# A change to a kernel

A Trainium2 kernel in raw Bass. Each change is traced through the code before it is run; then its result is given, and at the end why.

## The inputs

From the reference program:

~~~python
kernel_name = 'mk_metaformer_d1_conv_nchw384_r4_bbacc4'
~~~

The reference program's inputs, by name, type and shape:

~~~text
x: float32 [4, 96, 56, 56]
L0_conv_xl: float32 [1]
L0_conv_qkv_w: float32 [288, 96]
L0_conv_proj_w: float32 [96, 96]
L0_conv_proj_b: float32 [96]
L0_ffn_gate_w: float32 [96, 4]
L0_ffn_gate_b: float32 [4]
L0_ffn_w1: float32 [4, 96, 384]
L0_ffn_b1: float32 [4, 384]
L0_ffn_w2: float32 [4, 384, 96]
L0_ffn_b2: float32 [4, 96]
~~~

## The kernel

This version passes the check below. Parts that the changes do not touch are left out, as marked.

~~~python
from contextlib import ExitStack
import numpy as np
import concourse.bass as bass
from concourse import mybir
F32 = mybir.dt.float32
F16 = mybir.dt.float16
I32 = mybir.dt.int32
ALU = mybir.AluOpType
ACT = mybir.ActivationFunctionType
AX = mybir.AxisListType
B, C, H, W = 4, 96, 56, 56
SP = 8
G = H // SP
GP = G + 2
N = G * G
K9 = 3 * GP
CELL = SP * SP
PT = 2 * CELL
T = (N + 1) // 2
TR = G
PAIRS = (G + 1) // 2
TU = 4
# ... lines 23 to 25 left out
TOK = B * IMG
# ... lines 27 to 29 left out
ZONE = 32
GROUPS = HEADS * ZONE // 128
E = 4
# ... lines 33 to 40 left out
XC = CE + 2
NP = GP * GP
XR = C + G
NLOG = K9 + E
# ... lines 45 to 50 stand in the diff
LAST_NORMAL = {3: 3, 6: 4, 9: 5, 12: 6}
SLOTS = (UNITS - 1) * E + 1
RING = 5
ALL = B * SLOTS
def adds_first(b, slot):
    return b + 1 < B and (11 <= slot < (18 if b + 2 < B else SLOTS - 2) or b > 0 and slot in (1, 2))
def own_unit(b, slot):
    return (FIRST_NORMAL if b == 0 else NORMAL if b + 1 < B else LAST_NORMAL).get(slot)
def tokens_of(t):
    return min(PT, IMG - t * PT)
def tiles(u):
    return range(u * TU, min(T, u * TU + TU))
# ... lines 63 to 97 left out
def build(nc, x, xtok, table, inner, cells, near, wqkv, wproj, bproj, projx, gate_w, gate_b, w1, b1, w2, b2, out):
    with ExitStack() as ctx:
        def sb(name, shape, dt=F32):
            return ctx.enter_context(nc.sbuf_tensor(name, shape, dt))
# ... lines 102 to 113 left out
        scrap = sb("scrap", [1, 8])
# ... lines 115 to 129 left out
        xt = sb("xt", [PT, B, T, XC])
# ... lines 131 to 133 left out
        rstd1 = sb("rstd1", [PT, B, T])
        rc = sb("rc", [PT, B, T])
# ... lines 136 to 139 left out
        rstd2 = sb("rstd2", [PT, T])
        mr = sb("mr", [PT, T])
# ... lines 142 to 144 left out
        newtp = sb("newtp", [PT, 2, T])
        seedp = sb("seedp", [PT, T])
        sg = sb("sg", [C, NP])
# ... lines 148 to 154 stand in the diff
        srec = sb("srec", [NP, 2])
        sftT = sb("sftT", [NP, C])
        sfn = sb("sfn", [C, N])
# ... lines 158 to 168 left out
        xs = sb("xs", [PT, T, C])
        x16 = sb("x16", [PT, T, 3, 128], F16)
        xhl = sb("xhl", [128, RING, TU, 3, PT], F16)
        gl = sb("gl", [PT, 2, T, E])
        gs = sb("gs", [PT, 3, T])
        gw = sb("gw", [PT, T, 3 * 7])
# ... lines 175 to 180 stand in the diff
        def super_weight(t):
            return affr[:, t * NP:(t + 1) * NP]
        def scale_affinities(engine, k0, k1):
            wide = affr[:].rearrange("p (k q) -> p k q", k=PAIRS)[:, :, 0:TR * NP].rearrange("p k (j n) -> p k j n", j=TR)
            narrow = aff[:].rearrange("p (k j) n -> p k j n", k=PAIRS)
            scale = affs[:, 2, :].rearrange("p (k j) -> p k j", k=PAIRS)
            lower = min(k1, PAIRS - 1)
            for p0, p1, last, j0, j1, at in ((0, PT, k1, 0, 3, 0), (0, PT, lower, 4, TR, GP), (0, CELL, k1, 3, 4, 0),
                                             (CELL, PT, lower, 3, 4, GP)):
                ins = engine.tensor_tensor(wide[p0:p1, k0:last, j0:j1, at:at + K9], narrow[p0:p1, k0:last, j0:j1, :],
                                           scale[p0:p1, k0:last, j0:j1].unsqueeze(3).to_broadcast(
                                               [p1 - p0, last - k0, j1 - j0, K9]), ALU.mult)
# ... lines 193 to 197 left out
        ps = ctx.enter_context(nc.psum_tensor("ps", [128, 8, BANK], F32))
        names = """
            tab_in small_in gatew_in weights_in w1_in near_in cells_in xa_in0 xa_in1 xa_in2 xa_in3
# ... lines 201 to 207 stand in the diff
            norm1_step norm2_step deviation_step attn_step gate_step last_unit_step""".split()
        S = {n: sem(n) for n in names}
        Y, SIDE = 6, 7
        IDLE = 2
        READER = {"SF": "act", "CEN": "act", "LOG": "dve", "SFT": "dve", "AFT": "act", "SUPT": "act", "QKV": "dve",
                  "SCO": "dve", "PRT": "act", "HEA": "dve", "HET": "act", "PRO": "dve", "PIX": "dve"}
        ROTATE = (SIDE, Y, 5, 4, 3)
        first = ([(0, "SF", k) for k in range(4)] + [(0, "CEN", 0)] + [(0, "LOG", k) for k in range(4)]
                 + [(0, "SFT", 0), (0, "SUPT", 0), (0, "AFT", 0), (0, "QKV", 0), (0, "AFT", 1), (0, "SCO", 0),
                    (0, "AFT", 2), (0, "PRT", 0), (0, "AFT", 3), (0, "HEA", 0), (0, "HET", 0), (0, "PRO", 0),
                    (0, "PRO", 1)] + [(0, "PIX", u) for u in range(UNITS)])
# ... lines 219 to 231 stand in the diff
                 (10, 1): (1, "PRO", 1)}
        EARLY.update({(11 + u, 1): (1, "PIX", u) for u in range(UNITS)})
        TABLE = {**EARLY, (12, 0): (2, "SF", 0), (14, 0): (2, "SF", 1), (16, 0): (2, "SF", 2), (18, 0): (2, "SF", 3),
                 (18, 1): (2, "CEN", 0), (19, 0): (2, "LOG", 0), (20, 0): (2, "LOG", 1), (21, 0): (2, "LOG", 2),
                 (22, 0): (2, "LOG", 3)}
        SHORT = EARLY
        BETWEEN_PRODUCTS = ("SF", "LOG")
        def pixels_over(b):
            return 17
        def unit_slots(b):
            return 17, 19 if b + 2 < B else 20, 23
        def side_at(b, slot, half):
            entry = (TABLE if b + 2 < B else SHORT).get((slot, half))
            if entry is None or b + entry[0] >= B:
                return None
            part, parts = entry[3:5] or (0, 1)
            return (b + entry[0], entry[1], entry[2]), part, parts
# ... lines 249 to 255 stand in the diff
                for half in range(2):
                    if read_at(b, slot, half):
                        visits.append((read_at(b, slot, half), SIDE))
        number = {v: n for n, (v, _) in enumerate(visits)}
        bank_of = {v: bank for v, bank in visits}
        def place(v):
            return ps[:, bank_of[v], :]
        def reader_of(v):
            return "side_" + READER[v[1]]
        def reads_up_to(v):
            return sum(reader_of(u) == reader_of(v) for u, _ in visits[0:number[v] + 1])
        def before_in_bank(v):
            same = [u for u, bank in visits[0:number[v]] if bank == bank_of[v]]
            return same[-1] if same else None
        def last_before_slots(bank):
            return [u for u, where in visits[0:ready_made] if where == bank][-1]
        block = ctx.enter_context(nc.Block())
        def rows_of(b, u):
            return xt[0:min(PT, unit_tokens(u)), b, tiles(u)[0]:tiles(u)[-1] + 1, :]
        def sum_bank(i):
            return SIDE if i == ALL - 2 else Y
        def half_tiles(k):
            return HALF_T[k], HALF_T[k + 1]
# ... lines 279 to 284 left out
        class Steps:
# ... lines 286 to 292 left out
            def link(self, ins):
                self.mark(ins)
                self.settle()
# ... lines 296 to 321 left out
        def _(sp):
            def load_tokens(b):
                for part, t0, t1 in (("a", 0, T // 2), ("b", T // 2, T)):
                    sp.dma_start(xt[:, b, t0:t1, :], xtok[:, b, t0:t1, :]).then_inc(S[f"x{part}_in{b}"], 16)
# ... lines 326 to 333 left out
            sp.wait_ge(S["side_done"], number[(0, "LOG", 3)] + 1)
            load_channels(1)
            load_tokens(3)
            sp.wait_ge(S["weights_set"], 1)
            sp.dma_start(b2_hl[1:2, :], b2_low[:]).then_inc(S["b2_moved"], 16)
            sp.wait_ge(S["w_hi"], 4)
            sp.dma_start(w1_a[C:128, :], w1_a[0:ZONE, :]).then_inc(S["w1_moved"], 16)
            sp.dma_start(w1_b[C:128, :], w1_a[ZONE:2 * ZONE, :]).then_inc(S["w1_moved"], 16)
            for c in range(CH):
                sp.dma_start(w1_c[(c + 1) * ZONE:(c + 2) * ZONE, :, :],
                             w1_a[2 * ZONE:C, :].rearrange("p (e h) -> p e h", e=E)[:, :, c * 128:(c + 1) * 128]
                             ).then_inc(S["w1_moved"], 16)
# ... lines 346 to 355 left out
            def turn_affinities(b):
                sp.wait_ge(S["aff_hi"], 2 * b + 2)
                sp.wait_ge(S["aff_lo"], b + 1)
                sp.wait_ge(S["side_done"], number[(b - 1, "PIX", UNITS - 1)] + 1)
# ... lines 360 to 384 left out
            sp.wait_ge(S["out_stored"], B * UNITS * 16)
        @block.gpsimd
        def _(pool):
# ... lines 388 to 392 left out
            def affinity_weights(b):
                pool.wait_ge(S["affr_ready"], 2 * b + 2)
                pool.wait_ge(S["aff_hi"], 2 * b)
                pool.wait_ge(S["aff_lo"], b)
                pool.tensor_tensor(affn[:], aff[:, 0:T, :], affs[:, 1, 0:T].unsqueeze(2).to_broadcast([PT, T, K9]),
                                   ALU.mult).then_inc(S["aff_ready"], 2)
# ... lines 399 to 402 left out
            def tokens_low(b, r):
                pool.wait_ge(S["xs_ready"], b * G + r + 1)
# ... lines 405 to 414 left out
            def deviation(b):
                pool.wait_ge(S["stats_done"], b)
                rstd = rstd1[:, b, :]
                variance(ps1, st1, momp, 1e-6)
                newton_begin(ps1, rstd, momp[:, 3, :], seedp)
                for _ in range(3):
                    newton_step(ps1, rstd, momp[:, 3, :], newtp)
                ps1.mark(pool.tensor_tensor(xt[:, b, :, CE], momp[:, 3, :], rstd, ALU.mult))
                ps1.mark(pool.tensor_tensor(momp[:, 0, :], st1[:, :, 1], st1[:, :, 4], ALU.add))
                ps1.link(pool.tensor_scalar(rc[:, b, :], rstd, float(C) ** -0.5 / (SP * SP), None, ALU.mult))
                ps1.link(pool.tensor_scalar(xt[:, b, :, CE + 1], momp[:, 0, :], -1.0, None, ALU.mult))
                pool.wait_ge(S["tab_in"], 16)
                pool.wait_ge(S["side_done"], number[(b - 1, "SF", 3)] + 1)
                pool.tensor_tensor(cellw[:], rstd.unsqueeze(2).to_broadcast([PT, T, 2]),
                                   onehot.unsqueeze(1).to_broadcast([PT, T, 2]), ALU.mult
                                   ).then_inc(S["cell_ready"], 1)
            def pixel_deviation(b, k):
                t0, t1 = FIRST_T[k], FIRST_T[k + 1]
                m, rstd = momp[:, :, t0:t1], rstd2[:, t0:t1]
                pool.wait_ge(S["pixels_done"], 2 * (b - 1) + k + 1)
                pool.wait_ge(S["xs_ready"], b * G if k else (b - 1) * G + 2)
                pool.wait_ge(S["gate_shifted"], b)
                ps1.mark(pool.tensor_tensor(m[:, 4, :], st2[:, t0:t1, 1], st2[:, t0:t1, 4], ALU.add))
                variance(ps1, st2[:, t0:t1, :], m, 1e-5)
                newton_begin(ps1, rstd, m[:, 3, :], seedp[:, t0:t1])
                for _ in range(3):
                    newton_step(ps1, rstd, m[:, 3, :], newtp[:, :, t0:t1])
                ps1.link(pool.tensor_tensor(m[:, 4, :], m[:, 4, :], rstd, ALU.mult))
                pool.tensor_scalar(mr[:, t0:t1], m[:, 4, :], -0.5, None, ALU.mult).then_inc(S["norm_ready"], 1)
            deviation(1)
# ... lines 445 to 447 left out
            pool.wait_ge(S["w_hi"], 4)
# ... lines 449 to 451 left out
            pool.tensor_tensor(w1_b[0:C, :], w1_st, w1_a[0:C, :], ALU.subtract).then_inc(S["w1_low"], 1)
            for r in range(2):
                tokens_low(0, r)
# ... lines 455 to 462 stand in the diff
                        if slot == 3:
                            affinity_weights(b + 1)
                        if slot == 5:
# ... lines 466 to 472 left out
                    if b == 0 and slot == 22:
                        deviation(3)
        @block.scalar
        def _(act):
# ... lines 477 to 493 left out
            def split_second_weights():
                act.wait_ge(S["weights_in"], 32)
                act.activation(w2_hi[:].rearrange("p a c -> p (a c)"), w2_st, ACT.Copy, scale=WS
                               ).then_inc(S["w_hi"], 1)
                act.activation(b2_hl[0:1, :], b2_st[:], ACT.Copy, scale=WS).then_inc(S["w_hi"], 1)
            def split_first_weights():
                act.wait_ge(S["w1_taken"], 1)
                act.activation(w1_a[0:C, :], w1_st, ACT.Copy, scale=WS).then_inc(S["w_hi"], 1)
            def scale_weights():
                act.activation(w2_f[:].rearrange("p a c -> p (a c)"), w2_st, ACT.Copy, scale=WS
                               ).then_inc(S["w_hi"], 1)
            def cells_summed(b, k):
                bank = opened((b, "SF", k))
# ... lines 507 to 510 left out
            def cells_centred(b):
                bank = opened((b, "CEN", 0))
                for i in range(3):
                    ins = act.copy(sfw[0:C, :, i * GP:(i + 1) * GP],
                                   bank[0:C, i * GP:(i + G) * GP].rearrange("p (r j) -> p r j", j=GP))
                ins.then_inc(S["side_act"], 1)
            def affinity_exponentials(b, k):
# ... lines 518 to 529 stand in the diff
                    if b == 1:
                        act.wait_ge(S["side_done"], number[(0, "AFT", 3)] + 1)
                    else:
# ... lines 533 to 535 left out
                for zone in (0, 2):
                    act.copy(aff16[:, :, zone * ZONE:zone * ZONE + K9], affn[:]).then_inc(S["aff_hi"], 1)
# ... lines 538 to 548 left out
            def attention_tanh(b):
                act.wait_ge(S["side_dve"], reads_up_to((b, "SCO", 0)))
                act.activation(prob[:], prob[:], ACT.Tanh, scale=0.5 * float(HD) ** -0.5).then_inc(S["prob_tanh"], 1)
                act.wait_ge(S["prob_tanh"], 2 * b - 1)
                act.activation(pden[:], prob[:], ACT.Copy, bias=1.0, scale=-1.0).then_inc(S["prob_tanh"], 1)
            def first_attention():
                act.wait_ge(S["side_dve"], reads_up_to((0, "SCO", 0)))
                act.activation(prob[:], prob[:], ACT.Exp, scale=float(HD) ** -0.5).then_inc(S["prob_ready"], 1)
# ... lines 557 to 574 left out
            def tokens_high(b, r):
                act.wait_ge(S["xs_ready"], b * G + r + 1)
# ... lines 577 to 580 left out
                    act.wait_ge(S["pool_set"], 8)
                rows = slice(tiles(r)[0], tiles(r)[-1] + 1)
                act.copy(x16[:, rows, 0:2, 0:C], xs[:, rows, :].unsqueeze(2).to_broadcast([PT, len(tiles(r)), 2, C])
# ... lines 584 to 591 stand in the diff
                if kind == "SF":
                    cells_summed(b, k)
                elif kind == "CEN":
# ... lines 595 to 605 left out
            def hidden_full(i):
                z = ps[:, CH * (i % 2):CH * (i % 2) + CH, 0:width(i)]
                act.wait_ge(S["z_done"], i + 1)
                if i < 3:
                    act.wait_ge(S["weights_set"], 2)
                    act.wait_ge(S["w1_low"], 1)
                    act.wait_ge(S["w_hi"], 4)
                elif whole(i - 3):
                    act.wait_ge(S["y_done"], i - 2)
                else:
                    act.wait_ge(S["hl_ready"], halved(i - 3))
                act.activation(h32[:, i % 3, :, 0:width(i)], z, ACT.Gelu, scale=1.0 / WS).then_inc(S["h_ready"], 1)
            def hidden_high(i):
                if whole(i):
                    return
                act.wait_ge(S["h_ready"], i + 1)
                if i >= 3:
                    act.wait_ge(S["y_done"], i - 2)
                act.copy(hh[:, i % 3, :, 0:width(i)], h32[:, i % 3, :, 0:width(i)]).then_inc(S["hh_ready"], 1)
# ... lines 625 to 627 left out
            affinity_exponentials(0, 0)
            split_second_weights()
            affinity_exponentials(0, 1)
# ... lines 631 to 640 left out
            heads_turned(0)
            cells_summed(1, 1)
            split_first_weights()
# ... lines 644 to 661 stand in the diff
                    side_read(read_at(b, slot, 1))
                if i + 2 < ALL:
                    hidden_full(i + 2)
                after = divmod(i + 1, SLOTS) + (0,)
                if i + 2 < ALL:
                    hidden_high(i + 2)
                if i + 1 < ALL and read_at(*after):
# ... lines 669 to 681 stand in the diff
                        projected_again(b + 1, slot - 9)
                    if slot - 1 in unit_slots(b):
                        tokens_high(b + 1, unit_slots(b).index(slot - 1))
                    if slot == 23:
                        if b + 2 < B:
                            affinity_exponentials(b + 2, 0)
                            affinity_exponentials(b + 2, 1)
                        gate_exponentials(b + 1)
        @block.vector
        def _(dve):
            n1, n2 = Steps(dve, "norm1_step"), Steps(dve, "norm2_step")
            at, gt = Steps(dve, "attn_step"), Steps(dve, "gate_step")
# ... lines 694 to 699 left out
            def statistics(b, t0, t1):
                if b > 1:
                    dve.wait_ge(S["cell_ready"], b)
                for part, first, last in (("a", 0, T // 2), ("b", T // 2, T)):
                    if t0 < last and t1 > first:
                        dve.wait_ge(S[f"x{part}_in{b}"], 16)
# ... lines 706 to 709 left out
                elif t1 == T:
                    ins.then_inc(S["stats_done"], 1)
            def first_deviation():
# ... lines 713 to 719 left out
                n1.mark(dve.scalar_tensor_tensor(out=xt[:, 0, :, CE + 1], in0=st1[:, :, 1], scalar=-1.0,
                                                 in1=st1[:, :, 4], op0=ALU.mult, op1=ALU.subtract))
                n1.mark(dve.tensor_scalar(rc[:, 0, :], rstd, float(C) ** -0.5 / (SP * SP), None, ALU.mult))
                n1.settle()
                dve.wait_ge(S["tab_in"], 16)
                dve.tensor_tensor(cellw[:], per_token(rstd, 2), onehot.unsqueeze(1).to_broadcast([PT, T, 2]),
                                  ALU.mult).then_inc(S["cell_ready"], 1)
            def logits(b, k):
                t0, t1 = logit_tiles(b, k)
                if b > 0 and k == 0:
                    dve.wait_ge(S["cell_ready"], b + 1)
                    dve.wait_ge(S["aff_ready"], 2 * b)
                    dve.wait_ge(S["affr_ready"], 2 * b)
                z = opened((b, "LOG", k))[0:PT, 0:(t1 - t0) * NLOG].rearrange("p (t n) -> p t n", n=NLOG)
                n1.mark(dve.tensor_tensor(aff[:, t0:t1, :], z[:, :, 0:K9], per_token(rc[:, b, t0:t1], K9), ALU.mult))
                dve.tensor_copy(xt[:, b, t0:t1, C:CE], z[:, :, K9:NLOG]).then_inc(S["side_dve"], 1)
            def affinity_shift(k):
                t0, t1 = half_tiles(k)
                n1.settle()
# ... lines 739 to 750 stand in the diff
                if b > 0:
                    dve.wait_ge(S["affr_ready"], 2 * b)
                n1.link(dve.tensor_reduce(affs[:, 1, t0:t1], aff[:, t0:t1, :], AX.X, ALU.add))
                n1.link(dve.reciprocal(affs[:, 1, t0:t1], affs[:, 1, t0:t1]))
                dve.tensor_tensor(affs[:, 2, t0:t1], affs[:, 1, t0:t1], rstd1[:, b, t0:t1], ALU.mult
                                  ).then_inc(S["scale_ready"], 1)
            def affinities_scaled_first(k):
                dve.wait_ge(S["scale_ready"], k + 1)
                scale_affinities(dve, 2 * k, 2 * k + 2).then_inc(S["affr_ready"], 1)
            def affinities_scaled(b):
                dve.wait_ge(S["scale_ready"], 2 * b + 2)
                dve.wait_ge(S["side_done"], number[(b - 1, "SFT", 0)] + 1)
                scale_affinities(dve, 0, PAIRS).then_inc(S["affr_ready"], 2)
            def first_weights(k):
                t0, t1 = half_tiles(k)
                dve.wait_ge(S["scale_ready"], k + 1)
                dve.tensor_tensor(affn[:, t0:t1, :], aff[:, t0:t1, :], per_token(affs[:, 1, t0:t1], K9), ALU.mult
                                  ).then_inc(S["aff_ready"], 1)
# ... lines 769 to 810 left out
            def add_pixels(b, r):
                bank = opened((b, "PIX", r))
                rows = rows_of(b, r)[:, :, 0:CE]
                dve.tensor_tensor(rows, rows, bank[0:rows.shape[0], 0:rows.shape[1] * CE].rearrange(
                    "p (t c) -> p t c", c=CE), ALU.add
                                  ).then_inc(S["side_dve"], 1)
            def pixel_statistics(b, r):
                dve.wait_ge(S["side_dve"], reads_up_to((b, "PIX", r)))
                if b > 0 and r == 0:
                    dve.wait_ge(S["norm_ready"], 2 * b)
                for t in tiles(r):
                    ins = dve.bn_stats(st2[:, t, :], xt[:, b, t, 0:C])
                if b == 0:
                    n2.mark(ins)
# ... lines 825 to 831 stand in the diff
                variance(n2, st2[:, t0:t1, :], m, 1e-5)
                newton_begin(n2, rstd, m[:, 3, :], seed[:, t0:t1])
                for _ in range(3):
                    newton_step(n2, rstd, m[:, 3, :], newt[:, :, t0:t1])
# ... lines 836 to 843 stand in the diff
                    ins = dve.tensor_scalar(xs[:, t, 0:C - 1], xt[:, b, t, 0:C - 1], rstd2[:, t:t + 1], mr[:, t:t + 1], ALU.mult,
                                            ALU.add)
                ins.then_inc(S["xs_ready"], 1)
            def over_experts(v):
                return per_token(v, E)
            def gate_logits(b):
                g = gl[:, b % 2, :, :]
                dve.wait_ge(S["norm_ready"], 2 * b + 2)
                if b >= 2:
                    dve.wait_ge(S["sum_done"], (b - 1) * SLOTS)
                gt.link(dve.tensor_tensor(g, xt[:, b, :, C:CE], over_experts(rstd2[:]), ALU.mult))
                gt.link(dve.tensor_tensor(g, g, gate_bb[0:PT, :].unsqueeze(1).to_broadcast([PT, T, E]), ALU.add))
                gt.link(dve.tensor_reduce(gs[:, 0, :], g, AX.X, ALU.max))
                dve.tensor_tensor(g, g, over_experts(gs[:, 0, :]), ALU.subtract).then_inc(S["gate_shifted"], 1)
            def gate_ranks(b):
                g = gl[:, b % 2, :, :]
                dve.wait_ge(S["gate_shifted"], b + 1)
                for d in range(1, E):
                    ins = dve.tensor_tensor(gw[:, :, (d - 1) * 7 + 3:(d - 1) * 7 + 3 + E - d], g[:, :, d:E],
                                            g[:, :, 0:E - d], ALU.is_gt)
                gt.link(ins)
                gt.link(dve.tensor_tensor(
                    gd[:, :, :, 0:3],
                    gw[:].rearrange("p t (d l) -> p t d l", l=7)[:, :, :, 3:7].rearrange("p t d e -> p t e d"),
# ... lines 868 to 873 stand in the diff
            def gate_weights(b):
                g = gl[:, b % 2, :, :]
                gt.settle()
                gt.link(dve.scalar_tensor_tensor(out=g, in0=ga[:], scalar=1.5, in1=ge[:], op0=ALU.is_lt, op1=ALU.mult))
                gt.link(dve.tensor_reduce(gs[:, 2, :], g, AX.X, ALU.add))
                gt.link(dve.scalar_tensor_tensor(out=gs[:, 2, :], in0=gs[:, 1, :], scalar=1e-9, in1=gs[:, 2, :],
                                                 op0=ALU.mult, op1=ALU.add))
                gt.link(dve.reciprocal(gs[:, 2, :], gs[:, 2, :]))
                dve.scalar_tensor_tensor(out=g, in0=g, scalar=1.0 / WS, in1=over_experts(gs[:, 2, :]), op0=ALU.mult,
                                         op1=ALU.mult).then_inc(S["gate_ready"], 1)
            def split_weights():
                dve.wait_ge(S["w_hi"], 2)
                for hi, lo, src in ((b2_hl[0:1, :], b2_low[:], b2_st[:]),
                                    (w2_hi[:].rearrange("p a c -> p (a c)"), w2_lo[:].rearrange("p a c -> p (a c)"), w2_st)):
                    dve.scalar_tensor_tensor(out=lo, in0=src, scalar=WS, in1=hi, op0=ALU.mult, op1=ALU.subtract
                                             ).then_inc(S["weights_set"], 1)
            def side_read(v):
                b, kind, k = v
                if kind == "LOG":
# ... lines 893 to 905 left out
            def low_part(i):
                if whole(i):
                    return
                dve.wait_ge(S["h_ready"], i + 1)
                dve.wait_ge(S["hh_ready"], halved(i))
                if i >= 2:
                    dve.wait_ge(S["y_done"], i - 1)
                n = width(i)
                dve.tensor_tensor(hl[:, i % 2, :, 0:n], h32[:, i % 3, :, 0:n], hh[:, i % 3, :, 0:n], ALU.subtract
                                  ).then_inc(S["hl_ready"], 1)
            def add_expert(i):
# ... lines 917 to 919 left out
                if slot == 0:
                    dve.wait_ge(S["gate_ready"], b + 1)
                if i > 0:
                    dve.wait_ge(S["sum_done"], i)
                for j in range(TU):
# ... lines 925 to 928 left out
                    ins = dve.scalar_tensor_tensor(out=xt[0:n, b, t, 0:C], in0=ps[0:n, sum_bank(i), j * C:(j + 1) * C],
# ... lines 930 to 956 left out
            affinity_sums(0, 0)
            affinities_scaled_first(0)
            logits(0, 3)
            affinity_shift(1)
            first_weights(0)
            affinity_sums(0, 1)
# ... lines 963 to 972 left out
            finish_heads(0)
            projected(0, 0)
            projected(0, 1)
# ... lines 976 to 1022 stand in the diff
                    side_read(second)
                if b + 1 == B and own_unit(b, slot) is not None:
                    normalise(b, own_unit(b, slot))
                if b > 0 and b + 1 < B:
                    if slot == 0:
                        affinity_sums(b + 1, 0)
                        affinity_sums(b + 1, 1)
                    if slot == 1:
                        affinities_scaled(b + 1)
                if b == 0 and slot in (18, 20):
                    statistics(3, *((6, 20) if slot == 18 else (20, T)))
                if b + 1 < B:
                    if second and second[1] == "PIX" and not late:
                        pixel_statistics(b + 1, second[2])
                    if slot in unit_slots(b):
                        normalise(b + 1, unit_slots(b).index(slot))
                if b + 2 < B and slot in (21, 22):
                    affinity_shift(slot - 21)
                if b + 1 < B:
# ... lines 1042 to 1049 left out
        def _(pe):
            def bank(v):
                u = before_in_bank(v)
                if u is not None:
                    pe.wait_ge(S[reader_of(u)], reads_up_to(u))
# ... lines 1055 to 1057 left out
            def sum_cells(b, k, part, parts):
                v = (b, "SF", k)
                if part == 0:
                    if k == 0:
                        pe.wait_ge(S["cell_ready"], b + 1)
# ... lines 1063 to 1072 left out
            def centre_cells(b):
                pe.wait_ge(S["side_act"], reads_up_to((b, "SF", 3)))
                o = bank((b, "CEN", 0))
                pe.matmul(o[0:C, 0:NP], centring, sg[:], start=True, stop=True).then_inc(S["side_done"], 1)
            def logits(b, k, part, parts):
                t0, t1 = logit_tiles(b, k)
                v = (b, "LOG", k)
                if part == 0:
                    if k == 0:
                        pe.wait_ge(S["side_act"], reads_up_to((b, "CEN", 0)))
                        pe.wait_ge(S["xch_in"], 16 * (b + 1))
                    bank(v)
                for t in [t0 + j for j in share(t1 - t0, part, parts)]:
                    for p0, p1, r in pieces(t):
                        at = (t - t0) * NLOG
                        copies = min(LOGIT_COPIES, (BANK - at) // NLOG) if b < 2 else 1
                        ins = pe.matmul(place(v)[p0:p1, at:at + copies * NLOG].rearrange("p (r n) -> p r n", n=NLOG),
                                        xch[:, t * PT + p0:t * PT + p1],
                                        sfw[:, r, :].unsqueeze(1).to_broadcast([XR, copies, NLOG]), start=True, stop=True,
                                        skip_group_check=True)
                if part == parts - 1:
                    ins.then_inc(S["side_done"], 1)
            def sum_super(b, part, parts):
# ... lines 1096 to 1098 left out
                for t in share(T, part, parts):
                    if t in HALF_T:
                        pe.wait_ge(S["affr_ready"], 2 * b + HALF_T.index(t) + 1)
# ... lines 1102 to 1115 left out
            def turn_super_back(b):
                pe.wait_ge(S["side_dve"], reads_up_to((b, "SFT", 0)))
                o = bank((b, "SUPT", 0))
                pe.transpose(o[0:C, 0:NP], sftT[:], ident[0:NP, 0:NP]).then_inc(S["side_done"], 1)
            def queries(b):
                pe.wait_ge(S["side_act"], reads_up_to((b, "SUPT", 0)))
# ... lines 1122 to 1127 left out
            def scores(b):
                pe.wait_ge(S["side_dve"], reads_up_to((b, "QKV", 0)))
# ... lines 1130 to 1141 left out
            def heads(b):
                pe.wait_ge(S["side_act"], reads_up_to((b, "PRT", 0)))
# ... lines 1144 to 1149 left out
            def turn_heads(b):
                pe.wait_ge(S["side_dve"], reads_up_to((b, "HEA", 0)))
                o = bank((b, "HET", 0))
                pe.transpose(o[0:C, 0:N], ao[:], ident[0:N, 0:N]).then_inc(S["side_done"], 1)
            def project(b, k):
                if k == 0:
                    pe.wait_ge(S["side_act"], reads_up_to((b, "HET", 0)))
# ... lines 1157 to 1161 left out
            def pixels(b, r):
                if b == 0:
                    pe.wait_ge(S["side_act"], reads_up_to((0, "AFT", tiles(r)[-1] // TR)))
# ... lines 1165 to 1168 left out
                pe.wait_ge(S["side_dve"], reads_up_to((b, "PRO", k)))
# ... lines 1170 to 1176 left out
            def side(v, part=0, parts=1):
                b, kind, k = v
                if kind == "SF":
                    sum_cells(b, k, part, parts)
                elif kind == "CEN":
                    centre_cells(b)
                elif kind == "LOG":
                    logits(b, k, part, parts)
                elif kind == "SFT":
                    sum_super(b, part, parts)
                elif kind == "AFT":
                    turn_affinities(b, k)
                elif kind == "SUPT":
                    turn_super_back(b)
                elif kind == "QKV":
                    queries(b)
                elif kind == "SCO":
                    scores(b)
                elif kind == "PRT":
                    turn_probabilities(b)
                elif kind == "HEA":
                    heads(b)
                elif kind == "HET":
                    turn_heads(b)
                elif kind == "PRO":
                    project(b, k)
                elif kind == "PIX":
                    pixels(b, k)
            def second_bias(i):
                y = ps[:, sum_bank(i), 0:TU * C].rearrange("p (t c) -> p t c", c=C)
                e = i % SLOTS % E
                if all_experts(i):
                    bias = b2_hl[0:ZONE, :].rearrange("p (t c) -> p t c", c=C)
                else:
                    bias = b2_hl[0:ZONE, e * C:(e + 1) * C].unsqueeze(1).to_broadcast([ZONE, TU, C])
                if sum_bank(i) == SIDE:
                    pe.wait_ge(S[reader_of(visits[-1][0])], reads_up_to(visits[-1][0]))
                elif i > 0:
                    pe.wait_ge(S["sum_done"], i if sum_bank(i - 1) == Y else i - 1)
                pe.matmul(y, ones16[0:ZONE, :], bias, start=True, stop=False, skip_group_check=True)
            def first_layer(i, between=None):
                b, slot = divmod(i, SLOTS)
                r, e = divmod(slot, E)
                full = 2 * CH * (width(i) // unit_tokens(r))
                if e == 0:
                    pe.wait_ge(S["turned"], (b * UNITS + r + 1) * 16)
                if i >= 2:
                    pe.wait_ge(S["h_ready"], i - 1)
                m = unit_tokens(r)
                at, last = (b * UNITS + r) % RING, len(tiles(r))
                for k in range(width(i) // m):
                    for part, ww in enumerate((w1_a, w1_b)):
                        for c in range(CH):
                            w0 = (e + k) * HID + c * 128
                            pe.matmul(ps[:, CH * (i % 2) + c, k * m:(k + 1) * m], ww[:, w0:w0 + 128],
                                      xhl[:, at, 0:last, part, 0:min(m, PT)], start=(part == 0), stop=False)
                            if between is not None:
                                side(between, (2 * k + part) * CH + c, full)
                    for c in range(CH):
                        rows = slice((c + 1) * ZONE, (c + 2) * ZONE)
                        ins = pe.matmul(ps[:, CH * (i % 2) + c, k * m:(k + 1) * m], w1_c[rows, e + k, :],
                                        xhl[rows, at, 0:last, 2, 0:min(m, PT)], start=False, stop=True)
                ins.then_inc(S["z_done"], 1)
            def second_layer(i):
                e = i % SLOTS % E
                y = ps[:, sum_bank(i), 0:TU * C].rearrange("p (t c) -> p t c", c=C)
                if all_experts(i):
                    parts = [(j * CELL, j) for j in range(E)]
                else:
                    parts = [(j * PT, e) for j in range(TU)]
# ... lines 1247 to 1266 left out
            def keep_busy(n):
                for _ in range(n):
                    pe.matmul(ps[:, IDLE, 0:TU * C], ones16[:], ones16[:, 0:C].unsqueeze(1).to_broadcast([128, TU, C]),
# ... lines 1270 to 1276 left out
            for v, _, part, parts in BEFORE:
                if v == (0, "LOG", 0):
# ... lines 1279 to 1283 left out
                    pe.wait_ge(S["ident16_set"], 1)
                if v == (0, "QKV", 0):
                    pe.wait_ge(S["near_in"], 16)
# ... lines 1287 to 1307 stand in the diff
                v = side_at(b, slot, 0)
                if v and v[0][1] in BETWEEN_PRODUCTS and i + 2 < ALL:
                    first_layer(i + 2, v[0])
                else:
                    if v:
                        side(*v)
                    if i + 2 < ALL:
                        first_layer(i + 2)
                second_bias(i)
                if side_at(b, slot, 1):
                    side(*side_at(b, slot, 1))
# ... lines 1319 to 1358 left out
~~~

## The check

Each version is built for the chip and then run in the instruction-level simulator with its race detector on. The run must end, and the outputs must be finite and agree with the reference within bounds. A version can fail by a data race, a semaphore race, a deadlock, NaN or inf, wrong values, a read of memory that it has not written, or a refusal by the build. The simulator fills memory that was never written with NaN and refuses most reads of bytes that still belong to an earlier tile.

## Change 1, to the kernel above

~~~diff
--- before.py
+++ after.py
@@ -45,6 +45,7 @@
 HALF_T = (0, 2 * TR, T)
 QUARTER_T = (0, 7, 14, 20, T)
 FIRST_T = (0, 2 * TU, T)
+START_T = (0, TU, T)
 CELL_COPIES, LOGIT_COPIES = 40, 4
 NORMAL = {3: 3, 4: 4, 8: 5, 10: 6}
 FIRST_NORMAL = {3: 3, 4: 4, 9: 5, 10: 6}
@@ -148,7 +149,6 @@
         sfw = sb("sfw", [XR, G, NLOG])
         aff = sb("aff", [PT, PAIRS * TR, K9])
         affn = sb("affn", [PT, T, K9])
-        affd = sb("affd", [PT, T - HALF_T[1], K9])
         affs = sb("affs", [PT, 3, PAIRS * TR])
         aff16 = sb("aff16", [PT, T, 128], F16)
         affT = sb("affT", [128, T, PT], F16)
@@ -175,6 +175,7 @@
         gd = sb("gd", [PT, T, E, 4])
         ga = sb("ga", [PT, T, E])
         ge = sb("ge", [PT, T, E])
+        gden = sb("gden", [PT, T, E])
         h32 = sb("h32", [128, 3, CH, UT])
         hh = sb("hh", [128, 3, CH, UT], F16)
         hl = sb("hl", [128, 2, CH, UT], F16)
@@ -201,7 +202,7 @@
             xb_in0 xb_in1 xb_in2 xb_in3
             xch_in b2_moved out_stored
             turned aff_turned zeros_set pool_set ident16_set gatew_done gatew_set w1_taken w1_low w1_moved w_hi weights_set
-            cell_ready stats_done pixels_done shifted exp_ready scale_ready aff_ready affr_ready aff_tanh
+            cell_ready stats_done pixels_done shifted exp_ready scale_ready aff_ready affr_ready gate_tanh
             aff_hi aff_lo prob_tanh prob_ready so_hi so_mid norm_ready xs_ready xhi_ready xlo_third xlo_ready
             gate_shifted gate_exp gate_ready
             side_done side_act side_dve z_done hh_ready h_ready hl_ready y_done sum_done
@@ -219,13 +220,12 @@
         then = {(0, "QKV", 0): [((1, "SF", 0), 0, 0, 2)], (0, "SCO", 0): [((1, "SF", 0), 0, 1, 2)],
                 (0, "HEA", 0): [((1, "SF", 1), 1, 0, 2)], (0, "HET", 0): [((1, "SF", 1), 1, 1, 2)],
                 (0, "PRO", 1): [((1, "SF", 2), 0, 0, 2)], (0, "PIX", 2): [((1, "SF", 2), 0, 1, 2)],
-                (0, "PIX", 3): [((1, "SF", 3), 1, 0, 1)], (0, "PIX", 4): [((1, "CEN", 0), 0, 0, 1)],
-                (0, "PIX", 6): [((1, "LOG", 0), Y, 0, 1), ((1, "LOG", 1), SIDE, 0, 2)]}
+                (0, "PIX", 3): [((1, "SF", 3), 1, 0, 1)], (0, "PIX", 4): [((1, "CEN", 0), 0, 0, 1), ((1, "LOG", 0), Y, 0, 1)],
+                (0, "PIX", 6): [((1, "LOG", 1), SIDE, 0, 1)]}
         PIXELS = (5, 4, 3, SIDE, 5, 4, 3)
         BEFORE = []
         for n, v in enumerate(first):
             BEFORE += [(v, PIXELS[v[2]] if v[1] == "PIX" else ROTATE[n % 5], 0, 1)] + then.get(v, [])
-        BETWEEN = [((1, "LOG", 1), SIDE, 1, 2)]
         EARLY = {(3, 1): (1, "SFT", 0, 0, 4), (4, 0): (1, "SFT", 0, 1, 4), (4, 1): (1, "SFT", 0, 2, 4),
                  (5, 0): (1, "SFT", 0, 3, 4), (5, 1): (1, "SUPT", 0), (6, 0): (1, "QKV", 0), (6, 1): (1, "SCO", 0),
                  (8, 1): (1, "PRT", 0), (9, 0): (1, "HEA", 0), (9, 1): (1, "HET", 0), (10, 0): (1, "PRO", 0),
@@ -249,7 +249,7 @@
         def read_at(b, slot, half):
             entry = side_at(b, slot, half)
             return entry[0] if entry and entry[1] == entry[2] - 1 else None
-        visits = [(v, bank) for v, bank, part, parts in BEFORE + BETWEEN if part == parts - 1]
+        visits = [(v, bank) for v, bank, part, parts in BEFORE if part == parts - 1]
         ready_made = len(visits)
         for b in range(B):
             for slot in range(SLOTS):
@@ -455,8 +455,8 @@
             for b in range(B):
                 for slot in range(SLOTS):
                     if b == 0 and slot == 1:
+                        deviation(2)
                         tokens_low(0, 2)
-                        deviation(2)
                     if own_unit(b, slot - 1) is not None:
                         tokens_low(b, own_unit(b, slot - 1))
                     if b + 1 < B:
@@ -518,12 +518,18 @@
                 t0, t1 = half_tiles(k)
                 act.wait_ge(S["shifted"], 2 * b + k + 1)
                 act.activation(aff[:, t0:t1, :], aff[:, t0:t1, :], ACT.Exp).then_inc(S["exp_ready"], 1)
-            def affinity_tanh():
-                t0, t1 = half_tiles(1)
-                act.wait_ge(S["shifted"], 4)
-                act.activation(aff[:, t0:t1, :], aff[:, t0:t1, :], ACT.Tanh, scale=0.5).then_inc(S["aff_tanh"], 1)
-                act.wait_ge(S["aff_tanh"], 1)
-                act.activation(affd[:], aff[:, t0:t1, :], ACT.Copy, bias=1.0, scale=-1.0).then_inc(S["aff_tanh"], 1)
+            def first_gate_tanh():
+                act.wait_ge(S["gate_shifted"], 1)
+                act.activation(ge[:], gl[:, 0, :, :], ACT.Tanh, scale=0.5).then_inc(S["gate_tanh"], 1)
+                act.wait_ge(S["gate_tanh"], 1)
+                act.activation(gden[:], ge[:], ACT.Copy, bias=1.0, scale=-1.0).then_inc(S["gate_tanh"], 1)
+            def normalise(r):
+                act.wait_ge(S["norm_ready"], 2)
+                act.wait_ge(S["xs_ready"], r)
+                for t in tiles(r):
+                    ins = act.activation(xs[:, t, 0:C - 1], xt[:, 0, t, 0:C - 1], ACT.Identity, bias=mr[:, t:t + 1],
+                                         scale=rstd2[:, t:t + 1])
+                ins.then_inc(S["xs_ready"], 1)
             def affinities_high(b):
                 act.wait_ge(S["aff_ready"], 2 * b + 2)
                 if b > 0:
@@ -584,8 +590,7 @@
                          ).then_inc(S["xhi_ready"], 1)
             def gate_exponentials(b):
                 act.wait_ge(S["gate_shifted"], b + 1)
-                if b > 0:
-                    act.wait_ge(S["gate_ready"], b)
+                act.wait_ge(S["gate_ready"], b)
                 act.activation(ge[:], gl[:, b % 2, :, :], ACT.Exp).then_inc(S["gate_exp"], 1)
             def side_read(v):
                 b, kind, k = v
@@ -644,18 +649,16 @@
             for k in range(2):
                 projected(0, k)
                 projected_again(0, k)
+            act.activation(scrap[:, 5:6], scrap[:, 0:1], ACT.Gelu)
             for k in range(2, 4):
                 cells_summed(1, k)
             cells_centred(1)
             tokens_high(0, 0)
+            hidden_full(0)
+            normalise(1)
             tokens_high(0, 1)
-            gate_exponentials(0)
-            affinity_exponentials(1, 0)
-            act.activation(scrap[:, 5:6], scrap[:, 0:1], ACT.Gelu)
-            hidden_full(0)
-            hidden_high(0)
+            first_gate_tanh()
             hidden_full(1)
-            hidden_high(1)
             for i in range(ALL):
                 b, slot = divmod(i, SLOTS)
                 if read_at(b, slot, 1):
@@ -669,13 +672,15 @@
                     side_read(read_at(*after))
                 if b + 1 < B and slot == 6:
                     attention_tanh(b + 1)
-                if i == 1:
+                if i == 0:
+                    normalise(2)
                     tokens_high(0, 2)
                 if own_unit(b, slot - 1) is not None:
                     tokens_high(b, own_unit(b, slot - 1))
                 if b + 1 < B:
                     if i == 0:
-                        affinity_tanh()
+                        affinity_exponentials(1, 0)
+                        affinity_exponentials(1, 1)
                     if slot == 4:
                         affinities_high(b + 1)
                     if slot in (9, 10):
@@ -739,12 +744,6 @@
                 n1.link(dve.tensor_reduce(affs[:, 0, t0:t1], aff[:, t0:t1, :], AX.X, ALU.max))
                 dve.tensor_tensor(aff[:, t0:t1, :], aff[:, t0:t1, :], per_token(affs[:, 0, t0:t1], K9), ALU.subtract
                                   ).then_inc(S["shifted"], 1)
-            def affinity_quotient():
-                t0, t1 = half_tiles(1)
-                dve.wait_ge(S["aff_tanh"], 2)
-                n1.link(dve.reciprocal(affd[:], affd[:]))
-                dve.scalar_tensor_tensor(out=aff[:, t0:t1, :], in0=aff[:, t0:t1, :], scalar=1.0, in1=affd[:], op0=ALU.add,
-                                         op1=ALU.mult).then_inc(S["exp_ready"], 1)
             def affinity_sums(b, k):
                 t0, t1 = half_tiles(k)
                 dve.wait_ge(S["exp_ready"], 2 * b + k + 1)
@@ -825,7 +824,7 @@
                 elif r in (1, G - 1):
                     ins.then_inc(S["pixels_done"], 1)
             def first_pixel_deviation(k):
-                t0, t1 = FIRST_T[k], FIRST_T[k + 1]
+                t0, t1 = START_T[k], START_T[k + 1]
                 m, rstd = mom2[:, :, t0:t1], rstd2[:, t0:t1]
                 n2.settle()
                 n2.mark(dve.tensor_tensor(m[:, 4, :], st2[:, t0:t1, 1], st2[:, t0:t1, 4], ALU.add))
@@ -836,8 +835,10 @@
                 dve.scalar_tensor_tensor(out=mr[:, t0:t1], in0=m[:, 4, :], scalar=-0.5, in1=rstd, op0=ALU.mult,
                                          op1=ALU.mult).then_inc(S["norm_ready"], 1)
             def normalise(b, r):
-                dve.wait_ge(S["norm_ready"], 2 * b + (1 if r < 2 else 2))
-                if b > 0:
+                dve.wait_ge(S["norm_ready"], 2 * b + (1 if r < (2 if b else 1) else 2))
+                if b == 0:
+                    dve.wait_ge(S["xs_ready"], r)
+                else:
                     dve.wait_ge(S["xhi_ready"], (b - 1) * G + r + 1)
                     dve.wait_ge(S["xlo_ready"], (b - 1) * G + r + 1)
                 for t in tiles(r):
@@ -868,6 +869,11 @@
                     gw[:, :, 2:20].rearrange("p t (d l) -> p t d l", l=6)[:, :, :, 0:E].rearrange("p t d e -> p t e d"),
                     ALU.subtract))
                 gt.mark(dve.tensor_reduce(ga[:], gd[:], AX.X, ALU.add))
+            def first_gate_quotient():
+                dve.wait_ge(S["gate_tanh"], 2)
+                gt.link(dve.reciprocal(gden[:], gden[:]))
+                dve.scalar_tensor_tensor(out=ge[:], in0=ge[:], scalar=1.0, in1=gden[:], op0=ALU.add, op1=ALU.mult
+                                         ).then_inc(S["gate_exp"], 1)
             def gate_sums(b):
                 dve.wait_ge(S["gate_exp"], b + 1)
                 gt.mark(dve.tensor_reduce(gs[:, 1, :], ge[:], AX.X, ALU.add))
@@ -976,47 +982,43 @@
             for r in range(G):
                 add_pixels(0, r)
                 pixel_statistics(0, r)
-                if r == 1:
+                if r == 0:
                     first_pixel_deviation(0)
                     normalise(0, 0)
-                    normalise(0, 1)
             first_pixel_deviation(1)
             gate_logits(0)
             logits(1, 0)
+            gate_ranks(0)
             affinity_shift(0)
-            gate_ranks(0)
+            first_gate_quotient()
             gate_sums(0)
             gate_weights(0)
-            low_part(0)
-            logits(1, 1)
-            affinity_shift(1)
             for i in range(ALL):
                 b, slot = divmod(i, SLOTS)
                 first, second = read_at(b, slot, 0), read_at(b, slot, 1)
                 if first and READER[first[1]] == "dve":
                     side_read(first)
-                late = b + 1 < B and slot == 7 or adds_first(b, slot)
+                late = b + 1 < B and slot == 7 or i == 2 or adds_first(b, slot)
                 if slot == 7 and b + 1 < B:
                     attention_weights(b + 1)
                 elif i + 1 < ALL and not late:
                     low_part(i + 1)
                 if second and READER[second[1]] == "dve" and second[1] != "PRO":
                     side_read(second)
-                if i == 0:
-                    normalise(0, 2)
                 if b + 1 < B and own_unit(b, slot) is not None:
                     normalise(b, own_unit(b, slot))
                 if b == 0 and slot == 8:
                     statistics(3, 0, 6)
-                if i == 1:
-                    affinity_quotient()
-                if b == 0 and slot in (1, 2):
-                    affinity_sums(1, slot - 1)
-                if i == 2:
-                    affinities_scaled(1)
                 if late and second and second[1] == "PIX":
                     pixel_statistics(b + 1, second[2])
                 add_expert(i)
+                if i == 0:
+                    logits(1, 1)
+                    affinity_shift(1)
+                if i == 1:
+                    affinity_sums(1, 0)
+                    affinity_sums(1, 1)
+                    affinities_scaled(1)
                 if late and i + 1 < ALL:
                     low_part(i + 1)
                 if second and second[1] == "PRO":
@@ -1287,21 +1289,18 @@
                     pe.wait_ge(S["small_in"], 64)
                     pe.wait_ge(S["gatew_set"], 3)
                     pe.wait_ge(S["pool_set"], 4)
-                if v == (1, "LOG", 1):
-                    pe.wait_ge(S["weights_set"], 2)
-                    pe.wait_ge(S["w1_low"], 1)
-                    pe.wait_ge(S["w_hi"], 4)
-                    pe.wait_ge(S["b2_moved"], 16)
-                    pe.wait_ge(S["w1_moved"], 5 * 16)
-                    for where in (0, 1):
-                        pe.wait_ge(S[reader_of(last_before_slots(where))], reads_up_to(last_before_slots(where)))
-                    first_layer(0)
                 side(v, part, parts)
+            pe.wait_ge(S["weights_set"], 2)
+            pe.wait_ge(S["w1_low"], 1)
+            pe.wait_ge(S["w_hi"], 4)
+            pe.wait_ge(S["b2_moved"], 16)
+            pe.wait_ge(S["w1_moved"], 5 * 16)
+            for where in (0, 1):
+                pe.wait_ge(S[reader_of(last_before_slots(where))], reads_up_to(last_before_slots(where)))
+            first_layer(0)
             for where in (3, 4, 5):
                 pe.wait_ge(S[reader_of(last_before_slots(where))], reads_up_to(last_before_slots(where)))
             first_layer(1)
-            for v, _, part, parts in BETWEEN:
-                side(v, part, parts)
             pe.wait_ge(S[reader_of(last_before_slots(Y))], reads_up_to(last_before_slots(Y)))
             for i in range(ALL):
                 b, slot = divmod(i, SLOTS)
~~~

### Trace

1. The diff, hunk by hunk.
 - `START_T = (0, TU, T)` = (0, 4, 25). With H=W=56, SP=8: G=7, N=49, T=25, TR=7, TU=4, PT=128.
 - `affd` is removed; `gden` [PT, T, E] is added.
 - Semaphore `aff_tanh` becomes `gate_tanh`.
 - `then`: (1,LOG,0) moves to after PIX 4 in bank Y; (1,LOG,1) comes whole after PIX 6 in SIDE. `BETWEEN` is gone.
 - Pool: `deviation(2)` goes before `tokens_low(0, 2)`.
 - ACT: `affinity_tanh` is out; `first_gate_tanh` and `normalise(r)` are in; the Gelu load, `hidden_full(0)` and the exponentials are reordered, and `hidden_high(0)`, `hidden_high(1)` are dropped.
 - DVE: `affinity_quotient` becomes `first_gate_quotient`; the normalise waits and the slot-loop order change.
 - PE: `first_layer(0)` follows all BEFORE entries.

2. Space: `affd` took 11·27·4 = 1188 bytes (K9 = 27, T−14 = 11). `gden` takes 25·4·4 = 400 bytes. Space shrinks.

3. PE bank order. PIXELS puts PIX 0..6 in 5,4,3,7,5,4,3. (1,LOG,0) in Y=6: `bank(v)` waits for the previous visit in bank 6. (1,LOG,1) in SIDE=7: the previous visits there include PIX 3, read by DVE `add_pixels(0,3)`, and any (1,SF,·) uses banks 0 and 1. `logits` for LOG,0 waits `side_act` up to CEN of batch 1. CEN stands just before it in the same `then` list, after PIX 4 in bank 0; ACT `cells_centred(1)` precedes `tokens_high(0, 0)`. No ACT work before it needs PIX 5 or later.

4. The reader count: `reads_up_to` counts visits in PE order, so each reader must read in visit order. DVE visits at the end: PIX 0..4, LOG(1,0), PIX 5, PIX 6, LOG(1,1). DVE code order: `for r in range(G): add_pixels(0, r)` reads PIX 0..6, then `logits(1, 0)`, then LOG 1 in slot 0. So the order differs: PIX 5 and 6 are read before LOG(1,0). Does that break a wait?
 `reads_up_to((1,LOG,0))` = n+1 with n the count through PIX 4. `reads_up_to((0,PIX,5))` = n+2, PIX 6 = n+3, LOG(1,1) = n+4. DVE increments: PIX 5 brings n+1, PIX 6 n+2, LOG(1,0) n+3.
 `pixel_statistics(0, 5)` waits `side_dve` ≥ n+2, right after `add_pixels(0,5)`, which brings only n+1. The next increment comes from `add_pixels(0,6)`, later on DVE itself. On the printed lines DVE would wait for ever.

5. Could an omitted line alter this? `pixel_statistics` begins, in full: `dve.wait_ge(S["side_dve"], reads_up_to((b, "PIX", r)))`, with no condition on b. The loop `add_pixels(0, r)` / `pixel_statistics(0, r)` is printed with its tail only changed. `reader_of(v)` is `"side_" + READER[v[1]]`, with LOG and PIX both "dve". `visits` takes every BEFORE entry with `part == parts - 1`; (1,LOG,0) has part 0, parts 1, so it counts. In the old code LOG(1,0) stood after PIX 6, agreeing with the DVE order.

6. Is LOG(1,0) really ahead of PIX 5 in `visits`? `BEFORE += [(v, ...)] + then.get(v, [])`: for v = (0,PIX,4) the list adds PIX 4, CEN(1), LOG(1,0); then PIX 5; then PIX 6 and LOG(1,1). Yes. `reads_up_to` sums over `visits[0:number[v] + 1]`, so PIX 5 includes LOG(1,0).

7. Can any other instruction raise `side_dve` by then? DVE program order before `pixel_statistics(0,5)` contains earlier reads and PIX 0..5 of batch 0. An earlier surplus would be needed: the wait at r=0..4 needs exactly the running count, and each DVE visit adds one (`.then_inc(S["side_dve"], 1)` in `logits` and `add_pixels`). The heads of other readers are partly unprinted, but `pe.wait_ge(S["side_dve"], reads_up_to(...))` uses them as exact counts. `side_dve` is raised by the read functions on the DVE; the lines for QKV, SCO, HEA, PRO are left out. Could `opened` wait with `number[v] + 1` and matter? It waits on `side_done`, raised by PE in visit order; for PIX 5 it needs PE past LOG(1,0), which needs `side_act` for CEN and `xch_in` of 32, both available.

8. Could PE also stall? PIX 5 in bank 4 waits for PIX 1's read, done. PE runs through PIX 6 (bank 3, PIX 2 read). LOG(1,1) in SIDE waits for PIX 3's read, count ≤ n−1, done. PE then waits for the last DVE reads before `first_layer(1)`: banks 3, 4, 5. `last_before_slots(3)` is PIX 6, needing n+3, which DVE cannot reach. So PE stops there as well, after `first_layer(0)`.

9. The remaining places.
 - `START_T`: ACT `normalise(1)` waits `norm_ready` 2 and `xs_ready` 1, with DVE's `normalise(0, 0)` raising the latter. DVE `normalise(0, 0)` needs `norm_ready` ≥ 1 and covers tiles 0..3, all of START_T's first part.
 - `first_pixel_deviation(0)` at r = 0 reads st2 tiles 0..3, written by `pixel_statistics(0, 0)`, marked on n2 and settled.
 - ACT `normalise(2)` waits `xs_ready` 2, raised by its own unit 1; DVE's `normalise(0, 3)` waits 3. The chain is ordered.
 - The quotient (1+tanh(x/2))/(1−tanh(x/2)) = exp(x). gl ≤ 0 after the maximum is subtracted, so the denominator is between 1 and 2. `ge` is overwritten by one engine after `gate_tanh` reaches 2.
 - `whole(0)`: `low_part(0)` and `hidden_high(0)` are dropped; `whole` itself is not printed, so whether slots 0 and 1 need low parts is undecided here.
 - Activation with ACT.Identity and [P,1] bias and scale from SBUF is a form the Trainium skill states for ScalarE.

10. Weighing. The deciding lines are `then`'s placement of LOG(1,0) before PIX 5 and `pixel_statistics`' wait on its own engine's counter. The count is one short at r = 5 on every schedule: the increment that would satisfy it stands later in the same in-order queue. The race of a reader order against a count never gets to yield wrong data, since the wait is too strong. The forecast is a deadlock in which DVE waits on `side_dve`, PE waits in turn before `first_layer(1)`, and ACT waits for `norm_ready` 2. The residual doubt is the unseen reader lines.

Verdict before the run: it deadlocks (chance of passing: 6 in 100).

### Result

The version deadlocked.

~~~text
DeadlockException: Deadlock detected!
simulate(): machine quiescent with 17 timeline(s) still parked — deadlock:
  core 0 I-2069: parked on SemWait { wait: SyncWait { sync_type: semaphore, id: 155, ant_name: Some("side_dve"), wait_mode: sem_ge_imm, wait_value: Some(17), wait_reg: None }, receive_overhead_ns: 7 }
  core 0 I-363: parked on SemWait { wait: SyncWait { sync_type: semaphore, id: 146, ant_name: Some("xs_ready"), wait_mode: sem_ge_imm, wait_value: Some(2), wait_reg: None }, receive_overhead_ns: 8 }
  core 0 I-4144: parked on SemWait { wait: SyncWait { sync_type: semaphore, id: 155, ant_name: Some("side_dve"), wait_mode: sem_ge_imm, wait_value: Some(18), wait_reg: None }, receive_overhead_ns: 12 }
[cut]
~~~

## Trying a fix

Steps 4 and 6 found it: `pixel_statistics(0, 5)` is the `side_dve` 17 wait, with 16 reached; 18 is step 8's PIX 6 wait on PE. `xs_ready` 2 is likely `tokens_low(0, 1)`. The message is cut. Visits must follow DVE's reads, so LOG(1,0) goes behind PIX 6.

~~~diff
--- before.py
+++ after.py
@@ -221,6 +221,6 @@
                 (0, "HEA", 0): [((1, "SF", 1), 1, 0, 2)], (0, "HET", 0): [((1, "SF", 1), 1, 1, 2)],
                 (0, "PRO", 1): [((1, "SF", 2), 0, 0, 2)], (0, "PIX", 2): [((1, "SF", 2), 0, 1, 2)],
-                (0, "PIX", 3): [((1, "SF", 3), 1, 0, 1)], (0, "PIX", 4): [((1, "CEN", 0), 0, 0, 1), ((1, "LOG", 0), Y, 0, 1)],
-                (0, "PIX", 6): [((1, "LOG", 1), SIDE, 0, 1)]}
+                (0, "PIX", 3): [((1, "SF", 3), 1, 0, 1)], (0, "PIX", 4): [((1, "CEN", 0), 0, 0, 1)],
+                (0, "PIX", 6): [((1, "LOG", 0), Y, 0, 1), ((1, "LOG", 1), SIDE, 0, 1)]}
         PIXELS = (5, 4, 3, SIDE, 5, 4, 3)
         BEFORE = []
~~~

PIX 5, PIX 6, LOG(1,0) and LOG(1,1) now count 16, 17, 18 and 19, the order in which DVE reads them, so each wait is met by an earlier increment. Bank Y is free as before the change, and no space is added. What remains is a fault the deadlock hid: the dropped `hidden_high` calls rest on the unprinted `whole`, and the new ACT normalise chain has not yet run. The printed waits show no cycle, so a pass is likely. Chance of passing: 82 in 100.

The patched version passed the check.

The pass confirms that the visit order now agrees with the DVE reads; the patched version was not run on a chip. The patch cures the fault and gives up one part of the change: PE no longer computes LOG(1,0) ahead of PIX 5 and 6. Calling `logits(1, 0)` in the DVE loop once `r` is 4 is another place to mend; no run printed here tested it. The tie of `xs_ready` 2 to `tokens_low(0, 1)` fits the printed wait `pool.wait_ge(S["xs_ready"], b * G + r + 1)`, but the message names no engine.

## Why change 1 failed

The semaphore `side_dve` counts DVE reads without naming them, and `reads_up_to` takes the count from `visits`. So such a count stands for the read of its visit only where the reads that the engine has made by then are the ones that `visits` lists up to it. Where the two orders differ, a wait can ask for a read that comes later, as here, or pass before the read it is meant for. The rule comes from the code. Before the change LOG(1,0) stood after PIX 6 in `then`, which matched the DVE order. A chip would hang too: the wait is an ordinary semaphore wait on an in-order queue (not run).

The trace in hindsight. Steps 4, 6 and 8 decided it and hold: the waits they derived are the parked ones. Step 7 rested on unprinted QKV, SCO, HEA and PRO reads adding one each; the parked wait shows that no surplus existed. Step 9 left `whole` undecided; the pass of the patched version indicates that the dropped low parts do no harm under the check.

To carry over. When a visit moves in a list from which semaphore counts are computed, check that each reader engine's program order still equals the list's order for that reader, and recount the first wait after the moved entry.
